# A change to a kernel

A Trainium2 kernel in Tile. Each change is traced through the code before it is run; then its result is given, and at the end why.

## The reference

~~~python
import numpy as np
import jax
import jax.numpy as jnp
def _softmax(x, axis=-1):
    return jax.nn.softmax(x, axis=axis)
def _gelu(x):
    return jax.nn.gelu(x, approximate=True)
def _silu(x):
    return jax.nn.silu(x)
def _sigmoid(x):
    return jax.nn.sigmoid(x)
def _layernorm(x, axis=-1, eps=1e-05):
    m = jnp.mean(x, axis=axis, keepdims=True)
    v = jnp.var(x, axis=axis, keepdims=True)
    return (x - m) / jnp.sqrt(v + eps)
def _scatter_add(tgt, idx, src, axis=0):
    return tgt.at[idx].add(src)
def _segment_sum(src, seg, n):
    return jax.ops.segment_sum(src, seg, n)
kernel_name = 'mk_xattn_ffn_d1_seqx_r8_828e6c'
def setup_inputs(seed: int=0):
    np.random.seed(seed)
    _w = jnp.asarray
    def _rec_inputs():
        import jax
        import jax.numpy as jnp
        _rk = jax.random.key(seed)
        x = 7.22e-05 + 1 * jax.random.normal(jax.random.fold_in(_rk, 1), (64, 128, 128), jnp.float32)
        _lenS = 128 - jax.random.randint(jax.random.fold_in(_rk, 7), (64,), 0, max(1, 128 // 4) + 1, jnp.int32)
        _lenS2 = 77 - jax.random.randint(jax.random.fold_in(_rk, 8), (64,), 0, max(1, 77 // 4) + 1, jnp.int32)
        _ctx_768P = jax.random.normal(jax.random.fold_in(_rk, 11), (64, 16, 96), jnp.float32)
        _ctx_768c = jax.random.dirichlet(jax.random.fold_in(_rk, 511), 0.3 * jnp.ones((16,), jnp.float32), (64, 77))
        _ctx_768t = jnp.einsum('bsk,bkd->bsd', _ctx_768c, _ctx_768P)
        _ctx_768t = _ctx_768t * jax.lax.rsqrt(jnp.mean(jnp.square(_ctx_768t)) + 1e-12) * 0.953939
        ctx_768 = 2.09791e-05 + 1.00001 * (_ctx_768t + 0.3 * jax.random.normal(jax.random.fold_in(_rk, 611), (64, 77, 96), jnp.float32))
        return (x, ctx_768)
    x, ctx_768 = _rec_inputs()
    def _L0_xattn_setup():
        import jax, jax.numpy as jnp
        import numpy as np
        NUM_HEADS = 16
        key = jax.random.key(seed)
        ks = jax.random.split(key, 8)
        dim, cond_dim = (128, 96)
        B, N, condN = (4, 256, 128)
        s = lambda k, shp, fan: jax.random.normal(k, shp, dtype=jnp.float32) * fan ** (-0.5)
        return {'x': jax.random.normal(ks[0], (B, N, dim), dtype=jnp.float32), 'cond': jax.random.normal(ks[1], (B, condN, cond_dim), dtype=jnp.float32), 'q_w': s(ks[2], (dim, dim), dim), 'q_b': jnp.zeros((dim,), jnp.float32), 'kv_w': s(ks[3], (cond_dim, 2 * dim), cond_dim), 'kv_b': jnp.zeros((2 * dim,), jnp.float32), 'proj_w': s(ks[4], (dim, dim), dim), 'proj_b': jnp.zeros((dim,), jnp.float32)}
    _L0_xattn_all = _L0_xattn_setup()
    _L0_xattn_in = {k: v for k, v in _L0_xattn_all.items() if k in ('q_w', 'q_b', 'kv_w', 'kv_b', 'proj_w', 'proj_b')}
    del _L0_xattn_all
    def _L0_ffn_setup():
        import jax, jax.numpy as jnp
        import numpy as np
        E = 8
        K = 2
        D = 128
        H = 4 * D
        EPS = 1e-05
        TEMP = 1.5
        key = jax.random.key(seed)
        ks = jax.random.split(key, 6)
        B, T = (2, 256)
        x = jax.random.normal(ks[0], (B, T, D), dtype=jnp.float32)
        gamma = jnp.ones((D,), dtype=jnp.float32)
        beta = jnp.zeros((D,), dtype=jnp.float32)
        router_w = jax.random.normal(ks[1], (E, D), dtype=jnp.float32) * 0.02
        W1 = jax.random.normal(ks[2], (E, D, H), dtype=jnp.float32) * 0.02
        W2 = jax.random.normal(ks[3], (E, H, D), dtype=jnp.float32) * 0.02
        return {'x': x, 'gamma': gamma, 'beta': beta, 'router_w': router_w, 'W1': W1, 'W2': W2}
    _L0_ffn_all = _L0_ffn_setup()
    _L0_ffn_in = {k: v for k, v in _L0_ffn_all.items() if k in ('gamma', 'beta', 'router_w', 'W1', 'W2')}
    del _L0_ffn_all
    return {'x': x, 'ctx_768': ctx_768, 'L0_xattn_q_w': _L0_xattn_in['q_w'], 'L0_xattn_q_b': _L0_xattn_in['q_b'], 'L0_xattn_kv_w': _L0_xattn_in['kv_w'], 'L0_xattn_kv_b': _L0_xattn_in['kv_b'], 'L0_xattn_proj_w': _L0_xattn_in['proj_w'], 'L0_xattn_proj_b': _L0_xattn_in['proj_b'], 'L0_ffn_gamma': _L0_ffn_in['gamma'], 'L0_ffn_beta': _L0_ffn_in['beta'], 'L0_ffn_router_w': _L0_ffn_in['router_w'], 'L0_ffn_W1': _L0_ffn_in['W1'], 'L0_ffn_W2': _L0_ffn_in['W2']}
def reference(x, ctx_768, L0_xattn_q_w, L0_xattn_q_b, L0_xattn_kv_w, L0_xattn_kv_b, L0_xattn_proj_w, L0_xattn_proj_b, L0_ffn_gamma, L0_ffn_beta, L0_ffn_router_w, L0_ffn_W1, L0_ffn_W2):
    import jax
    import jax.numpy as jnp
    def _L0_xattn_ref(x, cond, q_w, q_b, kv_w, kv_b, proj_w, proj_b):
        import jax, jax.numpy as jnp
        import numpy as np
        NUM_HEADS = 16
        B, N, C = x.shape
        condN = cond.shape[1]
        H = NUM_HEADS
        hd = C // H
        scale = hd ** (-0.5)
        q = (x @ q_w + q_b).reshape(B, N, H, hd).transpose(0, 2, 1, 3)
        kv = (cond @ kv_w + kv_b).reshape(B, condN, 2, H, hd)
        k = kv[:, :, 0].transpose(0, 2, 1, 3)
        v = kv[:, :, 1].transpose(0, 2, 1, 3)
        attn = jnp.einsum('bhnd,bhmd->bhnm', q * scale, k)
        attn = jax.nn.softmax(attn, axis=-1)
        out = jnp.einsum('bhnm,bhmd->bhnd', attn, v)
        out = out.transpose(0, 2, 1, 3).reshape(B, N, C)
        return out @ proj_w + proj_b
    def _L0_ffn_ref(x, gamma, beta, router_w, W1, W2):
        import jax, jax.numpy as jnp
        import numpy as np
        E = 8
        K = 2
        D = 128
        H = 4 * D
        EPS = 1e-05
        TEMP = 1.5
        res = x
        mu = jnp.mean(x, axis=-1, keepdims=True)
        var = jnp.mean(jnp.square(x - mu), axis=-1, keepdims=True)
        xn = (x - mu) * jax.lax.rsqrt(var + EPS) * gamma + beta
        logits = jnp.einsum('btd,ed->bte', xn, router_w)
        probs = jax.nn.softmax(logits / TEMP, axis=-1)
        w, idx = jax.lax.top_k(probs, K)
        wdense = jnp.sum(jax.nn.one_hot(idx, E, dtype=w.dtype) * w[..., None], axis=-2)
        h = jax.nn.silu(jnp.einsum('btd,edf->betf', xn, W1))
        y = jnp.einsum('betf,efd->betd', h, W2)
        out = jnp.einsum('bte,betd->btd', wdense, y)
        return out + res
    x = x + _L0_xattn_ref(_layernorm(x, axis=-1), ctx_768, L0_xattn_q_w, L0_xattn_q_b, L0_xattn_kv_w, L0_xattn_kv_b, L0_xattn_proj_w, L0_xattn_proj_b)
    x = x + _L0_ffn_ref(_layernorm(x, axis=-1), L0_ffn_gamma, L0_ffn_beta, L0_ffn_router_w, L0_ffn_W1, L0_ffn_W2)
    return x
_drawn_inputs = setup_inputs
def setup_inputs(seed=0):
    import zlib
    import numpy as np
    out = dict(_drawn_inputs(seed))
    spreads = {'L0_xattn_q_b': (0.0, 0.347),
     'L0_xattn_kv_b': (0.0, 0.1),
     'L0_xattn_proj_b': (0.0, 0.1),
     'L0_ffn_gamma': (1.0, 0.6),
     'L0_ffn_beta': (0.0, 0.8)}
    factors = {'L0_ffn_router_w': 8.0, 'L0_ffn_W1': 8.0, 'L0_ffn_W2': 8.0}
    for name, (base, spread) in spreads.items():
        noise = np.random.default_rng([zlib.crc32(name.encode()), seed]).standard_normal(out[name].shape)
        drawn = base * np.exp(spread * noise) if base else spread * noise
        out[name] = jnp.asarray(drawn.astype(out[name].dtype))
    for name, factor in factors.items():
        out[name] = (out[name] * factor).astype(out[name].dtype)
    return out
~~~

## The kernel

This version passes the check below. Parts that the changes do not touch are left out, as marked.

~~~python
from contextlib import ExitStack
import concourse.bass as bass
import concourse.tile as tile
from concourse import bass_utils, mybir
from concourse._compat import with_exitstack
from concourse.masks import make_identity, make_upper_triangular
F32 = mybir.dt.float32
F16 = mybir.dt.float16
I32 = mybir.dt.int32
AF = mybir.ActivationFunctionType
ALU = mybir.AluOpType
AX = mybir.AxisListType
PSUM = bass.MemoryType.PSUM
P = 128
NB = 64
NK = 77
NH = 16
HD = 8
CD = 96
NE = 8
HF = 512
G = 4
# ... lines 23 to 33 stand in the diff
def merge(*streams):
    order = [(t, n, f) for n, s in enumerate(streams) for t, f in s]
    order.sort(key=lambda o: (o[0], o[1]))
    for _, _, f in order:
        f()
def over(lo, hi, steps):
    n = len(steps)
    return [(lo + (hi - lo) * (i + 0.5) / n, f) for i, f in enumerate(steps)]
@with_exitstack
def kernel_body(ctx, tc, x, cond, q_w, q_b, kv_w, kv_b, proj_w, proj_b, gamma, beta, router_w, W1, W2, out):
    nc = tc.nc
    scale = float(HD) ** -0.5
    cp = ctx.enter_context(tc.tile_pool(name="const", bufs=1))
    p1 = ctx.enter_context(tc.tile_pool(name="p1", bufs=1))
    p2 = ctx.enter_context(tc.tile_pool(name="p2", bufs=2))
    p3 = ctx.enter_context(tc.tile_pool(name="p3", bufs=3))
    pools = {}
    for tag, n in [(t, n) for t, n in PS.items() if n]:
        pools[tag] = ctx.enter_context(tc.tile_pool(name=f"ps_{tag}", bufs=n, space=PSUM))
    def psum(use, shape, dt, name):
        tag = USE[use]
        return pools[tag].tile(shape, dt, tag=tag, name=name)
    xbt = x.rearrange("b p d -> p b d")
    cbt = cond.rearrange("b p d -> p b d")
    obt = out.rearrange("b p d -> p b d")
    ident = cp.tile([P, P], F32, name="ident")
    make_identity(nc, ident)
    ident16 = cp.tile([P, P], F16, name="ident16")
    nc.vector.tensor_copy(ident16, ident)
    tri = cp.tile([P, P], F16, name="tri")
    make_upper_triangular(nc, tri, val=1.0, diag=False)
    ones16 = cp.tile([P, P], F16, name="ones16")
    nc.vector.memset(ones16, 1.0)
    one1 = cp.tile([1, 1], F32, name="one1")
    nc.vector.memset(one1, 1.0)
    nhalf = cp.tile([P, 1], F32, name="nhalf")
    nc.vector.memset(nhalf, -0.5)
    onesb = cp.tile([P, 4, 32], F32, name="onesb")
# ... lines 72 to 81 stand in the diff
        nc.scalar.dma_start(out=t, in_=src)
        return t
    def brow(src, n, name):
        t = cp.tile([P, n], F32, name=name)
        nc.scalar.dma_start(out=t, in_=src.unsqueeze(0).broadcast_to([P, n]))
        return t
    wq = load([P, P], q_w, "wq")
    wkv = cp.tile([P, 2 * P], F32, name="wkv")
    nc.vector.memset(wkv[CD:P], 0.0)
    nc.scalar.dma_start(out=wkv[0:CD], in_=kv_w)
    nc.scalar.dma_start(out=wkv[CD : CD + 1], in_=kv_b.unsqueeze(0))
    wp = load([P, P], proj_w, "wp")
    qbr = load([1, P], q_b.unsqueeze(0), "qbr")
    rw = load([NE, P], router_w, "rw")
# ... lines 96 to 98 left out
    bps = psum("x", [P, 512], F32, "bps")
    nc.tensor.matmul(bps[:, 0:1], lhsT=qbr, rhs=one1, start=True, stop=True)
    qb = cp.tile([P, 1], F32, name="qb")
    nc.vector.tensor_copy(qb, bps[:, 0:1])
    mskc = cp.tile([P, 1], F32, name="mskc")
    nc.gpsimd.memset(mskc, 0.0)
    for h in range(NH):
        nc.gpsimd.affine_select(
            out=mskc, in_=mskc, compare_op=ALU.not_equal, fill=-1.0, base=-HD * h, pattern=[[0, 1]], channel_multiplier=1
        )
    kbds, qss = [], []
    for n in range(3):
        kbd = cp.tile([P, 4, 4, G * NK], F16, name=f"kbd{n}")
        nc.gpsimd.memset(kbd, 0.0)
        kbds.append(kbd)
        qss.append(cp.tile([P, 4, G * P], F16, name=f"qs{n}"))
    qt = cp.tile([P, 4, G * P], F16, name="qt")
    nc.vector.memset(qt[:, 3, :], 0.0)
    kt = cp.tile([P, 4, G * NK], F16, name="kt")
    nc.vector.tensor_copy(kt[:, 3, :], mskc.broadcast_to([P, G * NK]))
    qds = [nc.dram_tensor(f"q_rows_{n}", (P, 4, G * P), F16).ap() for n in range(2)]
    kds = [nc.dram_tensor(f"k_rows_{n}", (P, 4, G * NK), F16).ap() for n in range(2)]
    rps = psum("x", [P, 512], F32, "rps")
    nc.tensor.transpose(rps[:, 0:NE], rw, ident[0:NE, 0:NE])
    rwt = cp.tile([P, NE], F32, name="rwt")
    nc.vector.tensor_scalar(rwt, rps[:, 0:NE], WS, None, ALU.mult)
# ... lines 125 to 146 stand in the diff
        nc.gpsimd.memset(v, 0.0)
        vpads.append(v)
    pts, cts = [], []
    for i in range(NPT):
        t = cp.tile([P, 4, 4, P], F32, name=f"pt{i}")
        nc.gpsimd.memset(t[64:P], 0.0)
        pts.append(t)
    for i in range(3):
        t = cp.tile([P, G * NK], F32, name=f"ct{i}")
        nc.vector.memset(t[CD:P], 0.0)
        nc.vector.memset(t[CD : CD + 1], 1.0)
        cts.append(t)
    fr = {}
    def front(k):
        d = fr[k] = {}
        b0 = k * G
        def s_load():
            d["x"] = p2.tile([P, G, P], F32, tag="x", name=f"x_{k}")
            nc.sync.dma_start(out=d["x"], in_=xbt[:, b0 : b0 + G, :])
            d["c"] = p2.tile([NK, G, CD], F32, tag="c", name=f"c_{k}")
            nc.sync.dma_start(out=d["c"], in_=cbt[:, b0 : b0 + G, :])
        def s_ctx():
            ps = psum("x", [P, 512], F32, f"cps_{k}")
            for b in range(G):
                nc.tensor.transpose(ps[0:CD, b * NK : (b + 1) * NK], d["c"][:, b, :], ident[0:NK, 0:NK])
            d["ct"] = cts[k % 3]
            nc.scalar.copy(d["ct"][0:CD], ps[0:CD, 0 : G * NK])
# ... lines 174 to 190 left out
        def s_xt():
            ps = psum("x", [P, 512], F32, f"xps_{k}")
            for b in range(G):
                nc.tensor.transpose(ps[:, b * P : (b + 1) * P], d["xn"][:, b, :], ident)
            d["xt"] = p2.tile([P, G * P], F32, tag="xt", name=f"xt_{k}")
# ... lines 196 to 202 left out
        def s_q():
            t, dr = qt, qds[k % 2]
            ps = psum("x", [P, 512], F32, f"qps_{k}")
            nc.tensor.matmul(ps, lhsT=wq, rhs=d["xt"], start=True, stop=True)
# ... lines 207 to 211 left out
        def s_k():
            t, dr = kt, kds[k % 2]
            ps = psum("x", [P, 512], F32, f"kps_{k}")
# ... lines 215 to 224 left out
        def s_v():
            ps = psum("x", [P, 512], F32, f"vps_{k}")
# ... lines 227 to 234 left out
        def s_max(b, g):
            ps = psum("s", [P, 512], F32, f"sps_{k}_{b}_{g}")
            nc.tensor.matmul(
                ps[:, 0 : 4 * NK],
# ... lines 239 to 243 left out
            nc.vector.tensor_reduce(
                d["m"][:, :, g, b], ps[:, 0 : 4 * NK].rearrange("p (i c) -> p i c", c=NK), AX.X, ALU.max
            )
        def s_mt():
            ps = psum("x", [64, P], F16, f"mps_{k}")
            nc.tensor.transpose(ps, d["m"].rearrange("p i g b -> p (i g b)"), ident16)
            mt = p2.tile([64, P], F16, tag="mt", name=f"mt_{k}")
            nc.scalar.copy(mt, ps)
            for i in range(4):
                r = 32 * i + 3
                nc.sync.dma_start(
                    out=d["qs"][r : r + 1].rearrange("o g (b n) -> o (g b) n", n=P), in_=mt[16 * i : 16 * i + 16, :]
                )
        return dict(
            load=[s_load],
            ln=[s_ln],
            qkv=[s_xt, s_ctx, s_k, s_q],
            v=[s_v],
# ... lines 262 to 275 stand in the diff
            d = fr[k]
# ... lines 277 to 284 stand in the diff
            for g in range(4):
                nc.tensor.matmul(
                    ps[:, g, :],
                    lhsT=d["ks"][:, g, i, b * NK : (b + 1) * NK],
                    rhs=d["qs"][:, g, b * P : (b + 1) * P],
                    start=True,
                    stop=True,
                )
            nc.scalar.activation(e["pt", b][0:NK, i], ps, AF.Exp, scale=scale)
        def s_av(b):
            d = fr[k]
            ps = psum("av", [P, 2, P], F32, f"av_{k}_{b}")
            pt = e["pt", b]
            for w in range(2):
                for i in range(4):
                    for j in range(4):
                        nc.tensor.matmul(
                            ps[32 * j : 32 * j + 32, w, :],
# ... lines 303 to 309 left out
            rd = p2.tile([P, P], F32, tag="rd", name=f"rd_{k}_{b}")
            nc.vector.reciprocal(rd, ps[:, 0, :])
            e["ot", b] = p2.tile([P, P], F32, tag="ot", name=f"ot_{k}_{b}")
            nc.vector.tensor_tensor(e["ot", b], ps[:, 1, :], rd, ALU.mult)
        def s_pp(b):
            d = fr[k]
            pp = psum("pp", [P, 512], F32, f"pp_{k}_{b}")
            nc.tensor.matmul(pp[:, 0:P], lhsT=e["ot", b], rhs=wp, start=True, stop=True)
            nc.vector.tensor_tensor(e["x1"][:, b, :], pp[:, 0:P], d["xb"][:, b, :], ALU.add)
            nc.vector.bn_stats(e["st"][:, b, :], e["x1"][:, b, :])
        def s_ln():
            mv = p2.tile([P, G, 2], F32, tag="mv1", name=f"mv1_{k}")
            for b in range(G):
                nc.vector.bn_aggr(mv[:, b, :], e["st"][:, b, :])
            r = p2.tile([P, 6, G], F32, tag="r1", name=f"r1_{k}")
            nb_ = nhalf.broadcast_to([P, G])
            V = nc.vector
            mu, va = mv[:, :, 0], mv[:, :, 1]
            V.tensor_scalar(r[:, 2, :], va, EPS, None, ALU.add)
            with tc.high_priority(HP):
                nc.gpsimd.tensor_tensor(r[:, 0, :], r[:, 2, :], nb_, ALU.pow)
            V.tensor_tensor(r[:, 3, :], r[:, 0, :], va, ALU.mult)
            V.tensor_tensor(r[:, 3, :], r[:, 3, :], r[:, 0, :], ALU.mult)
            V.tensor_scalar(r[:, 3, :], r[:, 3, :], EPS, None, ALU.add)
            with tc.high_priority(HP):
                nc.gpsimd.tensor_tensor(r[:, 1, :], r[:, 3, :], nb_, ALU.pow)
            V.tensor_scalar(r[:, 2, :], r[:, 0, :], 1.0, None, ALU.add)
            V.scalar_tensor_tensor(r[:, 3, :], mu, -1.0, r[:, 0, :], ALU.mult, ALU.mult)
            V.tensor_tensor(r[:, 4, :], r[:, 0, :], r[:, 1, :], ALU.mult)
# ... lines 339 to 345 stand in the diff
            for b in range(G):
                x1 = e["x1"][:, b, :]
                nc.scalar.activation(
                    base[:, b, :], x1, AF.Identity, bias=r[:, 3, b : b + 1], scale=r[:, 2, b : b + 1]
                )
            with tc.high_priority(HP):
                nc.gpsimd.tensor_tensor(xf, xf, gab.unsqueeze(1).broadcast_to([P, G, P]), ALU.mult)
            with tc.high_priority(HP):
                nc.gpsimd.tensor_tensor(xf, xf, beb.unsqueeze(1).broadcast_to([P, G, P]), ALU.add)
# ... lines 355 to 361 stand in the diff
                    nc.tensor.transpose(ps[:, b, a, :], xs[:, b, a, :], ident16)
            xt = p2.tile([P, G, 2, P], F16, tag="xft", name=f"xft_{k}")
            nc.scalar.copy(xt, ps)
            pl = psum("f", [P, 512], F32, f"lgp_{k}")
            for b in range(G):
                o = pl[:, b * NE : (b + 1) * NE]
# ... lines 368 to 580 stand in the diff
    def put(lo, hi, fs):
        steps.append(over(lo, hi, fs))
    for k in range(NG):
        f, b_ = fronts[k], backs[k]
        s_ = float(k)
        put(s_ + AT["load"], s_ + AT["load"] + 0.1, f["load"])
        put(s_ + AT["ln"], s_ + AT["ln"] + 0.1, f["ln"])
        put(s_ + AT["qkv"], s_ + AT["qkv"] + 0.3, f["qkv"])
        put(s_ + AT["v"], s_ + AT["v"] + 0.1, f["v"])
        put(s_ + AT["mx"], s_ + AT["mx2"], f["mx"])
        put(s_ + AT["mt"], s_ + AT["mt"] + 0.05, f["mt"])
        put(s_ + AT["ln1"], s_ + AT["ln1"] + 0.1, b_["ln"])
        put(s_ + AT["lg"], s_ + AT["lg"], b_["lg"])
    for n in range(NB + 2):
        at = []
        for q in range(4):
            if n < NB:
                at.append(lambda n=n, q=q: backs[n // G]["st"](n % G, q))
            if q == 1 and 0 < n <= NB:
                at.append(lambda n=n: backs[(n - 1) // G]["av"]((n - 1) % G))
# ... lines 601 to 621 stand in the diff
    "ctx_768",
    "L0_xattn_q_w",
    "L0_xattn_q_b",
    "L0_xattn_kv_w",
    "L0_xattn_kv_b",
    "L0_xattn_proj_w",
    "L0_xattn_proj_b",
    "L0_ffn_gamma",
# ... lines 630 to 634 left out
_OUTS = [((NB, P, P), "float32")]
def kernel(**inputs):
# ... lines 637 to 643 left out
    for name in _INS:
        a = _np.ascontiguousarray(inputs[name])
        arrays[f"in_{name}_dram"] = a
        args.append(nc.dram_tensor(f"in_{name}_dram", a.shape, _mybir.dt.from_np(a.dtype), kind="ExternalInput").ap())
    for i, (shape, dtype) in enumerate(_OUTS):
        dt = _mybir.dt.from_np(_np.dtype(dtype))
        args.append(nc.dram_tensor(f"out_{i}_dram", shape, dt, kind="ExternalOutput").ap())
# ... lines 651 to 654 left out
~~~

## The check

Each version is built for the chip and then run in the instruction-level simulator with its race detector on. The run must end, and the outputs must be finite and agree with the reference within bounds. A version can fail by a data race, a semaphore race, a deadlock, NaN or inf, wrong values, a read of memory that it has not written, or a refusal by the build. The simulator fills memory that was never written with NaN and refuses most reads of bytes that still belong to an earlier tile. Tile gives a tile its slot at its first write; tiles of one tag take their slots in the order in which the code first writes them, while other ready work may be reordered; a deadlock over slots is found when the kernel is built.

## Change 1, to the kernel above

~~~diff
--- before.py
+++ after.py
@@ -23,11 +23,13 @@
 NG = NB // G
 EPS = 1e-5
 WS = 64.0
-CHUNKS = [3, 4, 4, 3, 2]
-NBASE = 10
-NXS = 7
+CHUNKS = [8, 7, 1]
+NBASE = 12
+NXS = 3
+NW = 4
+NX = 3
 NPT = 2
-AT = dict(load=-3.0, ln=-2.4, qkv=-1.7, v=-0.75, mx=-0.95, mx2=-0.25, mt=-0.2, ln1=1.35, lg=1.65, route=1.7, sc=1.6, fd=0.1, cd=1.0, tail=2.0)
+AT = dict(load=-3.0, ln=-2.4, qkv=-1.7, v=-0.75, mx=-0.95, mx2=-0.25, mt=-0.2, ln1=1.35, lg=1.65, route=1.7, sc=0.4, fd=0.1, pace=0.09, wl=3.0, xl=2.0, cg=0.02, cd=0.25)
 HP = 1
 PS = dict(av=1, s=3, mm=2, st=2)
 USE = dict(av="av", pp="mm", s="s", x="mm", f="mm", st="st", h="s", d="s", y="s")
@@ -72,10 +74,31 @@
     nc.vector.memset(onesb, 0.0)
     for i in range(4):
         nc.vector.memset(onesb[0:NK, i, 8 * i : 8 * i + 8], 1.0)
-    tmax = max(2 * G * c + 7 for c in CHUNKS)
+    ck, starts, chunk_of = {}, [], []
+    for c, n in enumerate(CHUNKS):
+        starts.append(sum(CHUNKS[:c]))
+        chunk_of += [c] * n
+        upto = [8 * i + 1 for i in range(n - 1)] + [8 * n + 7]
+        ck[c] = dict(n=n, cap=n * G * P + P, steps=[v - u for u, v in zip([0] + upto, upto)], xs={}, base={})
+    tmax = max(max(C["steps"]) for C in ck.values())
     io_e = cp.tile([P, NE], F32, name="io_e")
     nc.gpsimd.iota(io_e, pattern=[[-1, NE]], base=NE, channel_multiplier=0, allow_small_or_imprecise_dtypes=True)
-    io_t = cp.tile([1, tmax, NE], F32, name="io_t")
+    cbase, cdone = [], []
+    for c in range(len(CHUNKS)):
+        t = cp.tile([P, NE], F32, name=f"cbase{c}")
+        nc.gpsimd.iota(t, pattern=[[ck[c]["cap"], NE]], base=0, channel_multiplier=0, allow_small_or_imprecise_dtypes=True)
+        cbase.append(t)
+        t = cp.tile([P, NE + 1], F32, name=f"cdone{c}")
+        nc.gpsimd.iota(
+            t, pattern=[[ck[c]["cap"] // P, NE + 1]], base=0, channel_multiplier=0, allow_small_or_imprecise_dtypes=True
+        )
+        cdone.append(t)
+    io_tok = cp.tile([P, G], F32, name="io_tok")
+    nc.gpsimd.iota(io_tok, pattern=[[2 * P, G]], base=0, channel_multiplier=2, allow_small_or_imprecise_dtypes=True)
+    tri9 = cp.tile([P, NE + 1, NE + 1], F32, name="tri9")
+    nc.gpsimd.iota(tri9, pattern=[[1, NE + 1], [-1, NE + 1]], base=0, channel_multiplier=0, allow_small_or_imprecise_dtypes=True)
+    nc.vector.tensor_scalar(tri9, tri9, 0.0, None, ALU.is_ge)
+    io_t = cp.tile([P, tmax, NE], F32, name="io_t")
     nc.gpsimd.iota(io_t, pattern=[[1, tmax], [0, NE]], base=0, channel_multiplier=0, allow_small_or_imprecise_dtypes=True)
     def load(shape, src, name):
         t = cp.tile(shape, F32, name=name)
@@ -125,22 +148,31 @@
     rwh = cp.tile([P, 2, NE], F16, name="rwh")
     nc.vector.tensor_copy(rwh[:, 0, :], rwt)
     nc.vector.tensor_tensor(rwh[:, 1, :], rwt, rwh[:, 0, :], ALU.subtract)
-    w1t = nc.dram_tensor("w1_split", (NE * P, 2 * HF), F16).ap()
-    disp = [nc.dram_tensor(f"disp_{i}", (tmax * P, 2 * P), F16).ap() for i in range(2)]
-    ybuf = [nc.dram_tensor(f"yexp_{i}", (tmax * P, P), F32).ap() for i in range(2)]
-    zt = cp.tile([P, 2 * P], F16, name="zt")
+    wt = nc.dram_tensor("w_rows", (NE * P, 2 * HF), F32).ap()
+    disp = [nc.dram_tensor(f"disp_{c}", (NE * C["cap"] + 7 * P, P + 2), F32).ap() for c, C in ck.items()]
+    ytok = [nc.dram_tensor(f"ytok_{c}", (2 * C["n"] * G * P, P), F32).ap() for c, C in ck.items()]
+    zt = cp.tile([P, P + 2], F32, name="zt")
     nc.vector.memset(zt, 0.0)
+    nc.vector.memset(zt[:, P : P + 1], float(4 * NB * P))
     def prep_expert(e):
-        w32 = p3.tile([P, HF], F32, tag="w2", name=f"w32_{e}")
+        w32 = p2.tile([P, HF], F32, tag="w32", name=f"w32_{e}")
         nc.sync.dma_start(out=w32, in_=W1[e])
-        wh = p3.tile([P, 2, HF], F16, tag="w1", name=f"wh_{e}")
-        nc.scalar.activation(wh[:, 0, :], w32, AF.Copy, scale=WS)
-        nc.vector.scalar_tensor_tensor(wh[:, 1, :], w32, WS, wh[:, 0, :], ALU.mult, ALU.subtract)
-        nc.sync.dma_start(out=w1t[e * P : (e + 1) * P, :], in_=wh.rearrange("p a f -> p (a f)"))
-    def zero_disp(i):
+        wh = p2.tile([P, 2 * HF], F32, tag="w1", name=f"wh_{e}", bufs=NW)
+        w16 = wh[:, 0:HF].bitcast(F16)
         nc.sync.dma_start(
-            out=disp[i].rearrange("(t p) d -> p t d", p=P), in_=zt.unsqueeze(1).broadcast_to([P, tmax, 2 * P])
+            out=wh[:, HF : 2 * HF].rearrange("p (c d) -> p c d", d=P),
+            in_=W2[e].rearrange("(c f) d -> f c d", f=P),
         )
+        nc.scalar.activation(w16[:, 0:HF], w32, AF.Copy, scale=WS)
+        nc.vector.scalar_tensor_tensor(w16[:, HF : 2 * HF], w32, WS, w16[:, 0:HF], ALU.mult, ALU.subtract)
+        nc.sync.dma_start(out=wt[e * P : (e + 1) * P, :], in_=wh)
+    def zero_tail(c):
+        n = NE * ck[c]["cap"]
+        i = nc.sync.dma_start(
+            out=disp[c][n : n + 7 * P, :].rearrange("(t p) d -> p t d", p=P), in_=zt.unsqueeze(1).broadcast_to([P, 7, P + 2])
+        ).ins
+        tc.add_to_no_dep_group(f"sc{c}", i)
+        ck[c]["wr", 0] = [i]
     vpads = []
     for i in range(2):
         v = cp.tile([P, G, 4, 4, 32], F32, name=f"vpad{i}")
@@ -262,14 +294,6 @@
             mx=[lambda b=b, g=g: s_max(b, g) for b in range(G) for g in range(4)],
             mt=[s_mt],
         )
-    ck = {c: dict(nb=G * n, nt=2 * G * n + 7) for c, n in enumerate(CHUNKS)}
-    def chunk_tiles(c):
-        nb = ck[c]["nb"]
-        ck[c].update(
-            lg=p2.tile([P, nb, NE], F32, tag="lg", name=f"lg_{c}"),
-            xs={},
-            base={},
-        )
     def back(k, c, kc):
         e = {}
         def s_st(b, i):
@@ -277,8 +301,6 @@
             if i == 0:
                 e["pt", b] = pts[(k * G + b) % NPT]
                 if b == 0:
-                    if kc == 0:
-                        chunk_tiles(c)
                     e["x1"] = p2.tile([P, G, P], F32, tag="x1", name=f"x1_{k}")
                     e["st"] = p2.tile([P, G, 6], F32, tag="st1", name=f"st1_{k}")
             ps = psum("st", [NK, 4, P], F32, f"stp_{k}_{b}_{i}")
@@ -339,7 +361,8 @@
             V.tensor_tensor(r[:, 5, :], r[:, 3, :], r[:, 1, :], ALU.mult)
             xf = p2.tile([P, G, P], F32, tag="xf", name=f"xf_{k}")
             base = ck[c]["base"][kc] = p2.tile([P, G, P], F32, tag="base", name=f"base_{k}", bufs=NBASE)
-            xs = ck[c]["xs"][kc] = p2.tile([P, G, 2, P], F16, tag="xs", name=f"xs_{k}", bufs=NXS)
+            ck[c]["xs"][kc] = p2.tile([P, G, P + 2], F32, tag="xs", name=f"xs_{k}", bufs=NXS)
+            xs = ck[c]["xs"][kc][:, :, 0:P].bitcast(F16).rearrange("p b (a d) -> p b a d", a=2)
             for b in range(G):
                 x1 = e["x1"][:, b, :]
                 nc.scalar.activation(xf[:, b, :], x1, AF.Identity, bias=r[:, 5, b : b + 1], scale=r[:, 4, b : b + 1])
@@ -355,7 +378,7 @@
             nc.vector.tensor_copy(xs[:, :, 0, :], xf)
             nc.vector.tensor_tensor(xs[:, :, 1, :], xf, xs[:, :, 0, :], ALU.subtract)
         def s_lg():
-            xs = ck[c]["xs"][kc]
+            xs = ck[c]["xs"][kc][:, :, 0:P].bitcast(F16).rearrange("p b (a d) -> p b a d", a=2)
             ps = psum("f", [P, G, 2, P], F16, f"xfp_{k}")
             for b in range(G):
                 for a in range(2):
@@ -368,213 +391,241 @@
                 nc.tensor.matmul(o, lhsT=xt[:, b, 0, :], rhs=rwh[:, 0, :], start=True, stop=False)
                 nc.tensor.matmul(o, lhsT=xt[:, b, 0, :], rhs=rwh[:, 1, :], start=False, stop=False)
                 nc.tensor.matmul(o, lhsT=xt[:, b, 1, :], rhs=rwh[:, 0, :], start=False, stop=True)
-            nc.vector.tensor_copy(
-                ck[c]["lg"][:, kc * G : (kc + 1) * G, :].rearrange("p b e -> p (b e)"), pl[:, 0 : G * NE]
-            )
+            lg = ck[c]["lg", kc] = p2.tile([P, G, NE], F32, tag="lg", name=f"lg_{k}")
+            nc.vector.tensor_copy(lg.rearrange("p b e -> p (b e)"), pl[:, 0 : G * NE])
         return dict(st=s_st, av=s_av, pp=s_pp, ln=[s_ln], lg=[s_lg])
-    def route(c):
+    def route(k, c, kc):
         C = ck[c]
-        nb, nt = C["nb"], C["nt"]
         V = nc.vector
-        def t3(name, tag, dt=F32):
-            return p1.tile([P, nb, NE], dt, tag=tag, name=f"{name}_{c}")
-        def t2(name, dt=F32):
-            return p1.tile([P, nb], dt, tag=name, name=f"{name}_{c}")
+        def t4(name):
+            return p1.tile([P, 2, G, NE], F32, tag=name, name=f"{name}_{k}")
+        def t2(name, shape=(P, G), dt=F32):
+            return p1.tile(list(shape), dt, tag=name, name=f"{name}_{k}")
         def bc(a):
-            return a.unsqueeze(2).broadcast_to([P, nb, NE])
-        pref = io_e.unsqueeze(1).broadcast_to([P, nb, NE])
-        lg = C["lg"]
-        hot, pr = [], []
-        oh = p1.tile([P, 2, nb, NE], F32, tag="oh", name=f"oh_{c}")
-        mx = p1.tile([P, 2, nb], F32, tag="mx", name=f"mx_{c}")
-        cur = lg
+            return a.unsqueeze(2).broadcast_to([P, G, NE])
+        if kc == 0:
+            C["run"] = cbase[c][:, :]
+            C["done"] = cdone[c][:, :]
+        pref = io_e.unsqueeze(1).broadcast_to([P, G, NE])
+        lg = C["lg", kc]
+        oh, tmp, cur = t4("oh"), t4("tmp"), lg
+        mx, f2 = t2("mx", (P, 2, G)), t2("f2", (P, 2, G))
         for j in range(2):
             V.tensor_reduce(mx[:, j, :], cur, AX.X, ALU.max)
-            q = t3(f"q{j}", "ta")
+            q = tmp[:, j]
             V.tensor_tensor(q, cur, bc(mx[:, j, :]), ALU.is_ge)
             V.tensor_tensor(q, q, pref, ALU.mult)
-            f = t2(f"f{j}")
-            V.tensor_reduce(f, q, AX.X, ALU.max)
-            V.tensor_tensor(oh[:, j], q, bc(f), ALU.is_ge)
+            V.tensor_reduce(f2[:, j, :], q, AX.X, ALU.max)
+            V.tensor_tensor(oh[:, j], q, bc(f2[:, j, :]), ALU.is_ge)
             if j == 0:
-                cur = t3("cur", "tb")
+                cur = t2("cur", (P, G, NE))
                 V.scalar_tensor_tensor(cur, oh[:, 0], -1e30, lg, ALU.mult, ALU.add)
-        ex = t3("ex", "tc")
+        tail = C["xs"][kc][:, :, P : P + 2]
+        V.tensor_copy(tail[:, :, 1], f2[:, 0, :])
+        V.tensor_scalar(tail[:, :, 0], io_tok, float(2 * kc * G * P), None, ALU.add)
+        both = t2("both", (P, G, NE), F16)
+        V.tensor_tensor(both, oh[:, 0], oh[:, 1], ALU.add)
+        pr = psum("f", [P, 512], F32, f"rank_{k}")
+        n = G * NE
+        for b in range(G):
+            for a in range(b + 1):
+                nc.tensor.matmul(
+                    pr[:, b * NE : (b + 1) * NE], lhsT=ones16 if a < b else tri, rhs=both[:, a, :], start=a == 0, stop=a == b
+                )
+        for b in range(G):
+            nc.tensor.matmul(
+                pr[:, n : n + NE], lhsT=ones16, rhs=both[:, b, :], start=b == 0, stop=b == G - 1
+            )
+        pos = t2("pos", (P, G, NE))
+        V.tensor_tensor(
+            pos,
+            pr[:, 0:n].rearrange("p (b e) -> p b e", e=NE),
+            C["run"][:, 0:NE].unsqueeze(1).broadcast_to([P, G, NE]),
+            ALU.add,
+        )
+        run = p2.tile([P, NE], F32, tag="run", name=f"run_{k}")
+        V.tensor_tensor(run, C["run"][:, 0:NE], pr[:, n : n + NE], ALU.add)
+        C["run"] = run
+        V.tensor_tensor(tmp, oh, pos.unsqueeze(1).broadcast_to([P, 2, G, NE]), ALU.mult)
+        V.tensor_reduce(f2, tmp, AX.X, ALU.add)
+        idx = C["idx", kc] = p2.tile([P, 2, G], I32, tag="idx", name=f"idx_{k}")
+        V.tensor_copy(idx, f2)
+        ex = t2("ex", (P, G, NE))
         V.tensor_tensor(ex, lg, bc(mx[:, 0, :]), ALU.subtract)
         nc.scalar.activation(ex, ex, AF.Exp, scale=1.0 / (1.5 * WS))
+        last = kc == C["n"] - 1
+        N = C["steps"][kc]
+        ci = p1.tile([P, NE], I32, tag="ci", name=f"ci_{k}")
+        if last:
+            C["zrow"] = p2.tile([1, NE], I32, tag="zrow", name=f"zrow_{k}")
+            V.tensor_copy(C["zrow"], run[0:1, :])
+            V.tensor_scalar(ci, run, 127.0, None, ALU.add)
+        else:
+            V.tensor_copy(ci, run)
+        V.tensor_scalar(ci, ci, 7, None, ALU.arith_shift_right)
+        full = p1.tile([P, NE + 1], F32, tag="full", name=f"full_{k}")
+        V.tensor_copy(full[:, 0:NE], ci)
+        V.tensor_copy(full[:, NE : NE + 1], cdone[c][:, NE : NE + 1])
+        av = p1.tile([P, NE + 1], F32, tag="avl", name=f"avl_{k}")
+        V.tensor_tensor(av, full, C["done"], ALU.subtract)
+        sq = p1.tile([P, NE + 1, NE + 1], F32, tag="sq", name=f"sq_{k}")
+        V.tensor_tensor(sq, tri9, av.unsqueeze(1).broadcast_to([P, NE + 1, NE + 1]), ALU.mult)
+        cum = p1.tile([P, NE + 1], F32, tag="cum", name=f"cum_{k}")
+        V.tensor_reduce(cum, sq, AX.X, ALU.add)
+        cmp_ = p1.tile([P, tmax, NE], F32, tag="cmp", name=f"cmp_{k}")
+        cm = cmp_[:, 0:N, :]
+        V.tensor_tensor(cm, io_t[:, 0:N, :], cum[:, 0:NE].unsqueeze(1).broadcast_to([P, N, NE]), ALU.is_ge)
+        ef = p1.tile([P, tmax], F32, tag="ef", name=f"ef_{k}")
+        V.tensor_reduce(ef[:, 0:N], cm, AX.X, ALU.add)
+        sel = C["sel", kc] = p2.tile([P, 2, tmax], I32, tag="sel", name=f"sel_{k}", bufs=3)
+        es = C["es", kc] = p2.tile([P, tmax], F32, tag="es", name=f"es_{k}", bufs=3)
+        V.tensor_scalar(es[:, 0:N], ef[:, 0:N], -1.0, float(NE), ALU.mult, ALU.add)
+        V.tensor_scalar(sel[:, 0, 0:N], ef[:, 0:N], float(NE - 1), float(P), ALU.min, ALU.mult)
+        val = p1.tile([P, NE + 1], F32, tag="val", name=f"val_{k}")
+        V.tensor_tensor(val, full, cum, ALU.subtract)
+        dl = p1.tile([P, NE], F32, tag="dl", name=f"dl_{k}")
+        V.tensor_tensor(dl, val[:, 1 : NE + 1], val[:, 0:NE], ALU.subtract)
+        V.tensor_tensor(cm, cm, dl.unsqueeze(1).broadcast_to([P, N, NE]), ALU.mult)
+        V.tensor_reduce(ef[:, 0:N], cm, AX.X, ALU.add)
+        V.tensor_tensor(ef[:, 0:N], ef[:, 0:N], io_t[:, 0:N, 0], ALU.add)
+        V.tensor_scalar(sel[:, 1, 0:N], ef[:, 0:N], val[:, 0:1], float(P), ALU.add, ALU.mult)
+        if not last:
+            mc = p1.tile([P, NE + 1], F32, tag="mc", name=f"mc_{k}")
+            V.tensor_scalar(mc, cum, float(N), None, ALU.min)
+            done = p2.tile([P, NE + 1], F32, tag="done", name=f"done_{k}")
+            V.tensor_tensor(done, C["done"], mc, ALU.add)
+            V.tensor_tensor(done[:, 1:NE], done[:, 1:NE], mc[:, 0 : NE - 1], ALU.subtract)
+            V.tensor_copy(done[:, NE : NE + 1], cdone[c][:, NE : NE + 1])
+            C["done"] = done
         sm = t2("sm")
         V.tensor_reduce(sm, ex, AX.X, ALU.add)
         V.reciprocal(sm, sm)
-        C["w"] = p2.tile([P, 2, nb], F32, tag="w", name=f"w_{c}", bufs=3)
-        t = t3("t", "ta")
-        for j in range(2):
-            V.tensor_tensor(t, ex, oh[:, j], ALU.mult)
-            s = t2(f"s{j}")
-            V.tensor_reduce(s, t, AX.X, ALU.add)
-            V.scalar_tensor_tensor(C["w"][:, j, :], s, 1.0 / (2.0 * WS), sm, ALU.mult, ALU.mult)
-        both = t3("both", "both", F16)
-        V.tensor_tensor(both, oh[:, 0], oh[:, 1], ALU.add)
-        pr_ = psum("f", [P, 512], F32, f"rank_{c}")
-        bf = both.rearrange("p b e -> p (b e)")
-        n = nb * NE
-        nc.tensor.matmul(pr_[:, 0:n], lhsT=tri, rhs=bf, start=True, stop=True)
-        nc.tensor.matmul(pr_[:, 256 : 256 + n], lhsT=ones16, rhs=bf, start=True, stop=True)
-        ca, cb = t3("ca", "tb"), t3("cb", "td")
-        V.memset(ca[:, 0:1, :], 0.0)
-        tot = pr_[:, 256 : 256 + n].rearrange("p (b e) -> p b e", e=NE)
-        V.tensor_copy(ca[:, 1:nb, :], tot[:, 0 : nb - 1, :])
-        sft = 1
-        while sft < nb:
-            V.tensor_copy(cb[:, 0:sft, :], ca[:, 0:sft, :])
-            V.tensor_tensor(cb[:, sft:nb, :], ca[:, sft:nb, :], ca[:, 0 : nb - sft, :], ALU.add)
-            ca, cb = cb, ca
-            sft *= 2
-        cnt = p1.tile([P, NE], F32, tag="cnt", name=f"cnt_{c}")
-        V.tensor_tensor(cnt, tot[:, nb - 1, :], ca[:, nb - 1, :], ALU.add)
-        ci = p1.tile([P, NE], I32, tag="ci", name=f"ci_{c}")
-        V.tensor_scalar(ci, cnt, 127.0, None, ALU.add)
-        V.tensor_scalar(ci, ci, 7, None, ALU.arith_shift_right)
-        a, b = (p1.tile([P, NE], F32, tag=f"te{i}", name=f"te{i}_{c}") for i in range(2))
-        tl = p1.tile([P, NE], F32, tag="tl", name=f"tl_{c}")
-        V.tensor_copy(tl, ci)
-        V.tensor_copy(a, ci)
-        for s_ in (1, 2, 4):
-            V.tensor_copy(b[:, 0:s_], a[:, 0:s_])
-            V.tensor_tensor(b[:, s_:NE], a[:, s_:NE], a[:, 0 : NE - s_], ALU.add)
-            a, b = b, a
-        ss = p1.tile([P, NE], F32, tag="ss", name=f"ss_{c}")
-        V.tensor_tensor(ss, a, tl, ALU.subtract)
-        V.tensor_scalar(ss, ss, 128.0, None, ALU.mult)
-        pos = t3("pos", "te")
-        V.tensor_tensor(pos, pr_[:, 0:n].rearrange("p (b e) -> p b e", e=NE), ca, ALU.add)
-        V.tensor_tensor(pos, pos, ss.unsqueeze(1).broadcast_to([P, nb, NE]), ALU.add)
-        C["idx"] = p2.tile([P, 2, nb], I32, tag="idx", name=f"idx_{c}", bufs=3)
-        for j in range(2):
-            V.tensor_tensor(t, pos, oh[:, j], ALU.mult)
-            f = t2(f"pf{j}")
-            V.tensor_reduce(f, t, AX.X, ALU.add)
-            V.tensor_copy(C["idx"][:, j, :], f)
-        te = p1.tile([1, nt, NE], F32, tag="tcmp", name=f"tcmp_{c}")
-        V.tensor_tensor(te, io_t[:, 0:nt, :], a[0:1, :].unsqueeze(1).broadcast_to([1, nt, NE]), ALU.is_ge)
-        ef = p1.tile([1, nt], F32, tag="ef", name=f"ef_{c}")
-        V.tensor_reduce(ef, te, AX.X, ALU.add)
-        V.tensor_scalar(ef, ef, float(NE - 1), None, ALU.min)
-        C["eid"] = p2.tile([1, nt], I32, tag="eid", name=f"eid_{c}")
-        V.tensor_copy(C["eid"], ef)
-    def scatter(c):
-        S = []
+        V.tensor_tensor(tmp, oh, ex.unsqueeze(1).broadcast_to([P, 2, G, NE]), ALU.mult)
+        V.tensor_reduce(f2, tmp, AX.X, ALU.add)
+        w = C["w", kc] = p2.tile([P, 2, G], F32, tag="w", name=f"w_{k}", bufs=NG)
+        V.scalar_tensor_tensor(w, f2, 1.0 / (2.0 * WS), sm.unsqueeze(1).broadcast_to([P, 2, G]), ALU.mult, ALU.mult)
+    def scatter(k, c, kc):
         C = ck[c]
+        W = f"sc{c}"
         def one(b, j):
             i = nc.gpsimd.indirect_dma_start(
-                out=disp[c % 2][0 : C["nt"] * P, :],
-                out_offset=bass.IndirectOffsetOnAxis(ap=C["idx"][:, j, b : b + 1], axis=0),
-                in_=C["xs"][b // G][:, b % G].rearrange("p a d -> p (a d)"),
+                out=disp[c][0 : NE * C["cap"], :],
+                out_offset=bass.IndirectOffsetOnAxis(ap=C["idx", kc][:, j, b : b + 1], axis=0),
+                in_=C["xs"][kc][:, b, :],
                 in_offset=None,
             ).ins
-            if b or j:
-                tc.declare_no_dep(i, group=f"sc{c}", reason="every slot is written by one token")
-            tc.add_to_no_dep_group(f"sc{c}", i)
-        for b in range(C["nb"]):
-            for j in range(2):
-                S.append(lambda b=b, j=j: one(b, j))
-        return S
-    def ffn(c):
-        S = []
+            tc.declare_no_dep(i, group=W, reason="every slot is written by one token")
+            tc.declare_no_dep(i, group=f"ld{c}", reason="loads before this read full tiles of earlier tokens")
+            tc.add_to_no_dep_group(W, i)
+            tc.add_to_no_dep_group(f"{W}_{kc}", i)
+            C.setdefault(("wr", kc), []).append(i)
+        return [lambda b=b, j=j: one(b, j) for b in range(G) for j in range(2)]
+    def pad(c):
         C = ck[c]
-        nt = C["nt"]
-        e = {}
-        def s_w(t):
-            ev = nc.sync.value_load(C["eid"][0:1, t : t + 1], min_val=0, max_val=NE - 1)
-            e["w1", t] = p3.tile([P, 2, 4, P], F16, tag="w1", name=f"w1_{c}_{t}")
-            nc.sync.dma_start(out=e["w1", t].rearrange("p a c f -> p (a c f)"), in_=w1t[bass.ds(ev * P, P), :])
-            e["w2", t] = p3.tile([P, 4, P], F32, tag="w2", name=f"w2_{c}_{t}")
-            nc.sync.dma_start(
-                out=e["w2", t], in_=W2.rearrange("e f d -> (e f) d")[bass.ds(ev * HF, HF), :].rearrange("(c f) d -> f c d", f=P)
+        W = f"sc{c}"
+        kc = C["n"] - 1
+        def one(e):
+            r = nc.sync.value_load(C["zrow"][0:1, e : e + 1], min_val=0, max_val=NE * C["cap"] - P)
+            i = nc.sync.dma_start(out=disp[c][bass.ds(r, P), :], in_=zt).ins
+            tc.declare_no_dep(i, group=W, reason="rows past the last token of an expert")
+            tc.declare_no_dep(i, group=f"ld{c}", reason="loads before this read full tiles")
+            tc.add_to_no_dep_group(W, i)
+            tc.add_to_no_dep_group(f"{W}_{kc}", i)
+            C.setdefault(("wr", kc), []).append(i)
+        return [lambda e=e: one(e) for e in range(NE)]
+    sync_dep = mybir.DependencyInfo(mybir.DependencyClass.Sync, mybir.DependencyReason.DATA)
+    ft = []
+    for c in range(len(CHUNKS)):
+        u = 0
+        for kc, n in enumerate(ck[c]["steps"]):
+            for t in range(n):
+                ft.append(dict(c=c, kc=kc, t=t, n=len(ft), end=(kc == ck[c]["n"] - 1 and t == n - 1)))
+    def ffn(F):
+        c, kc, t, n = F["c"], F["kc"], F["t"], F["n"]
+        C = ck[c]
+        hi = (NE * C["cap"] // P + 7) * P
+        e = F
+        def s_w():
+            ev = nc.sync.value_load(C["sel", kc][0:1, 0, t : t + 1], min_val=0, max_val=(NE - 1) * P)
+            e["w"] = p2.tile([P, 2 * HF], F32, tag="w1", name=f"w1_{n}", bufs=NW)
+            nc.sync.dma_start(out=e["w"], in_=wt[bass.ds(ev, P), :])
+        def s_x():
+            rv = nc.sync.value_load(C["sel", kc][0:1, 1, t : t + 1], min_val=0, max_val=hi - P)
+            e["xd"] = p2.tile([P, P + 2], F32, tag="xd", name=f"xd_{n}", bufs=NX)
+            i = nc.sync.dma_start(out=e["xd"], in_=disp[c][bass.ds(rv, P), :]).ins
+            for q in range(kc + 1, C["n"]):
+                tc.declare_no_dep(i, group=f"sc{c}_{q}", reason="a full tile of earlier tokens")
+            if t == 0:
+                for q in range(kc + 1):
+                    for w in C.get(("wr", q), []):
+                        tc.add_manual_dep(i, w.name, sync_dep, reason="rows of the tile")
+            tc.add_to_no_dep_group(f"ld{c}", i)
+        def s_t():
+            ps = psum("d", [P, 2, P], F16, f"dps_{n}")
+            x16 = e["xd"][:, 0:P].bitcast(F16)
+            for a in range(2):
+                nc.tensor.transpose(ps[:, a, :], x16[:, a * P : (a + 1) * P], ident16)
+            e["yi"] = p2.tile([P, 1], I32, tag="yi", name=f"yi_{n}", bufs=4)
+            nc.vector.scalar_tensor_tensor(
+                e["yi"], e["xd"][:, P + 1 : P + 2], C["es", kc][:, t : t + 1], e["xd"][:, P : P + 1], ALU.not_equal, ALU.add
             )
-        def s_x(u):
-            n = min(4, nt - u)
-            e["xd", u] = p2.tile([P, 4, 2 * P], F16, tag="xd", name=f"xd_{c}_{u}")
-            nc.sync.dma_start(
-                out=e["xd", u][:, 0:n, :], in_=disp[c % 2][u * P : (u + n) * P, :].rearrange("(t p) d -> p t d", p=P)
-            )
-        def s_t(t):
-            if t == 0:
-                for u in range(min(3, nt)):
-                    s_w(u)
-                s_x(0)
-            if t + 3 < nt:
-                s_w(t + 3)
-            if t % 4 == 0 and t + 4 < nt:
-                s_x(t + 4)
-            xd = e["xd", t - t % 4]
-            ps = psum("d", [P, 2, P], F16, f"dps_{c}_{t}")
-            for a in range(2):
-                nc.tensor.transpose(ps[:, a, :], xd[:, t % 4, a * P : (a + 1) * P], ident16)
-            e["xt", t] = p2.tile([P, 2, P], F16, tag="dxt", name=f"dxt_{c}_{t}")
-            nc.scalar.copy(e["xt", t], ps)
-        def s_h(t):
-            w1 = e["w1", t]
-            xt = e["xt", t]
-            h = psum("h", [P, 4, P], F32, f"h_{c}_{t}")
+            e["xt"] = p2.tile([P, 2, P], F16, tag="dxt", name=f"dxt_{n}")
+            nc.scalar.copy(e["xt"], ps)
+        def s_h():
+            w1 = e["w"][:, 0:HF].bitcast(F16).rearrange("p (a c f) -> p a c f", a=2, f=P)
+            xt = e["xt"]
+            h = psum("h", [P, 4, P], F32, f"h_{n}")
             for f in range(4):
                 nc.tensor.matmul(h[:, f, :], lhsT=w1[:, 0, f, :], rhs=xt[:, 0, :], start=True, stop=False)
                 nc.tensor.matmul(h[:, f, :], lhsT=w1[:, 0, f, :], rhs=xt[:, 1, :], start=False, stop=False)
                 nc.tensor.matmul(h[:, f, :], lhsT=w1[:, 1, f, :], rhs=xt[:, 0, :], start=False, stop=True)
-            th = p2.tile([P, 4, P], F32, tag="th", name=f"th_{c}_{t}")
+            th = p2.tile([P, 4, P], F32, tag="th", name=f"th_{n}")
             nc.scalar.activation(th, h, AF.Tanh, scale=0.5 / WS)
-            e["hs", t] = p2.tile([P, 4, P], F32, tag="hs", name=f"hs_{c}_{t}")
-            nc.vector.scalar_tensor_tensor(e["hs", t], th, 1.0, h, ALU.add, ALU.mult)
-        def s_y(t):
-            hs = e["hs", t]
-            w2 = e["w2", t]
-            if t % 4 == 0:
-                e["ys"] = p2.tile([P, 4, P], F32, tag="ys", name=f"ys_{c}_{t}")
-            ps = psum("y", [P, P], F32, f"yps_{c}_{t}")
+            e["hs"] = p2.tile([P, 4, P], F32, tag="hs", name=f"hs_{n}")
+            nc.vector.scalar_tensor_tensor(e["hs"], th, 1.0, h, ALU.add, ALU.mult)
+        def s_y():
+            w2 = e["w"][:, HF : 2 * HF].rearrange("p (c d) -> p c d", d=P)
+            ps = psum("y", [P, P], F32, f"yps_{n}")
             for f in range(4):
-                nc.tensor.matmul(ps, lhsT=hs[:, f, :], rhs=w2[:, f, :], start=(f == 0), stop=(f == 3))
-            ys = e["ys"]
-            nc.scalar.copy(ys[:, t % 4, :], ps)
-            if t % 4 == 3 or t == nt - 1:
-                n = t % 4 + 1
-                t0 = t - t % 4
-                nc.sync.dma_start(
-                    out=ybuf[c % 2][t0 * P : (t0 + n) * P, :].rearrange("(t p) d -> p t d", p=P), in_=ys[:, 0:n, :]
-                )
-        def nop():
-            pass
-        for t in range(nt + 2):
-            S.append((lambda t=t: s_t(t)) if t < nt else nop)
-            S.append((lambda t=t: s_h(t - 1)) if 0 < t <= nt else nop)
-            S.append((lambda t=t: s_y(t - 2)) if t > 1 else nop)
-        return S
+                nc.tensor.matmul(ps, lhsT=e["hs"][:, f, :], rhs=w2[:, f, :], start=(f == 0), stop=(f == 3))
+            ys = p2.tile([P, P], F32, tag="ys", name=f"ys_{n}", bufs=NX)
+            nc.scalar.copy(ys, ps)
+            rows = 2 * C["n"] * G * P
+            i = nc.gpsimd.indirect_dma_start(
+                out=ytok[c],
+                out_offset=bass.IndirectOffsetOnAxis(ap=e["yi"], axis=0),
+                in_=ys,
+                in_offset=None,
+                bounds_check=rows - 1,
+                oob_is_err=False,
+            ).ins
+            tc.declare_no_dep(i, group=f"y{c}", reason="every row goes to a slot of its own")
+            tc.add_to_no_dep_group(f"y{c}", i)
+        return dict(w=s_w, x=s_x, t=s_t, h=s_h, y=s_y)
     def combine(c):
         S = []
         C = ck[c]
         e = {}
-        def one(b):
-            if b % G == 0:
-                e["o"] = p2.tile([P, G, P], F32, tag="o", name=f"o_{c}_{b}")
-            g = p2.tile([P, 2, P], F32, tag="g", name=f"g_{c}_{b}", bufs=4)
-            for j in range(2):
-                nc.gpsimd.indirect_dma_start(
-                    out=g[:, j, :],
-                    out_offset=None,
-                    in_=ybuf[c % 2][0 : C["nt"] * P, :],
-                    in_offset=bass.IndirectOffsetOnAxis(ap=C["idx"][:, j, b : b + 1], axis=0),
-                )
-            t = p2.tile([P, P], F32, tag="cmb", name=f"cmb_{c}_{b}")
-            w = C["w"]
-            nc.vector.scalar_tensor_tensor(t, g[:, 0, :], w[:, 0, b : b + 1], C["base"][b // G][:, b % G, :], ALU.mult, ALU.add)
-            nc.vector.scalar_tensor_tensor(e["o"][:, b % G, :], g[:, 1, :], w[:, 1, b : b + 1], t, ALU.mult, ALU.add)
-            if b % G == G - 1:
-                bb = starts[c] * G + b - G + 1
-                nc.sync.dma_start(out=obt[:, bb : bb + G, :], in_=e["o"])
-        for b in range(C["nb"]):
-            S.append(lambda b=b: one(b))
+        def s_g(kc):
+            e["g", kc] = p2.tile([P, G, 2, P], F32, tag="g", name=f"g_{c}_{kc}")
+            nc.sync.dma_start(
+                out=e["g", kc].rearrange("p b j d -> p b (j d)"),
+                in_=ytok[c][2 * kc * G * P : 2 * (kc + 1) * G * P, :].rearrange("(b p j) d -> p b (j d)", p=P, j=2),
+            )
+        def s_o(kc, b):
+            if b == 0:
+                e["o"] = p2.tile([P, G, P], F32, tag="o", name=f"o_{c}_{kc}")
+            g, w = e["g", kc][:, b], C["w", kc]
+            t = p2.tile([P, P], F32, tag="cmb", name=f"cmb_{c}_{kc}_{b}")
+            nc.vector.scalar_tensor_tensor(t, g[:, 0, :], w[:, 0, b : b + 1], C["base"][kc][:, b, :], ALU.mult, ALU.add)
+            nc.vector.scalar_tensor_tensor(e["o"][:, b, :], g[:, 1, :], w[:, 1, b : b + 1], t, ALU.mult, ALU.add)
+            if b == G - 1:
+                b0 = (starts[c] + kc) * G
+                nc.sync.dma_start(out=obt[:, b0 : b0 + G, :], in_=e["o"])
+        for kc in range(C["n"]):
+            S.append(lambda kc=kc: s_g(kc))
+            S += [lambda kc=kc, b=b: s_o(kc, b) for b in range(G)]
         return S
-    starts = [sum(CHUNKS[:c]) for c in range(len(CHUNKS))]
-    ends = [starts[c] + CHUNKS[c] - 1 for c in range(len(CHUNKS))]
-    chunk_of = [c for c, n in enumerate(CHUNKS) for _ in range(n)]
     fronts = [front(k) for k in range(NG)]
     backs = [back(k, chunk_of[k], k - starts[chunk_of[k]]) for k in range(NG)]
     steps = []
@@ -601,21 +652,35 @@
             if q == 0 and n > 1:
                 at.append(lambda n=n: backs[(n - 2) // G]["pp"]((n - 2) % G))
         put(n / G, (n + 1) / G, at)
-    put(0.0, 0.3, [lambda i=i: zero_disp(i) for i in range(2)])
-    put(0.3, 2.3, [lambda e=e: prep_expert(e) for e in range(NE)])
-    route_at = [ends[c] + AT["route"] for c in range(len(CHUNKS))]
-    sc_len = [AT["sc"] * CHUNKS[c] / 4.0 for c in range(len(CHUNKS))]
-    f_at = []
-    for c in range(len(CHUNKS)):
-        f_at.append(max([route_at[c] + sc_len[c] + AT["fd"]] + [t + 0.3 for t in f_at[-1:]]))
-    f_at.append(f_at[-1] + AT["tail"])
-    for c in range(len(CHUNKS)):
-        r = route_at[c]
-        put(r, r, [lambda c=c: route(c)])
-        put(r + 0.02, r + 0.02 + sc_len[c], scatter(c))
-        put(f_at[c], f_at[c + 1], ffn(c))
-        e_ = f_at[c + 1] + 0.02
-        put(e_, e_ + AT["cd"] * CHUNKS[c] / 4.0, combine(c))
+    put(0.0, 0.3, [lambda i=i: zero_tail(i) for i in range(len(CHUNKS))])
+    put(0.3, 2.0, [lambda e=e: prep_expert(e) for e in range(NE)])
+    avail = {}
+    for k in range(NG):
+        c = chunk_of[k]
+        kc = k - starts[c]
+        r = k + AT["route"]
+        put(r, r, [lambda k=k, c=c, kc=kc: route(k, c, kc)])
+        put(r + 0.02, r + 0.02 + AT["sc"], scatter(k, c, kc))
+        if kc == ck[c]["n"] - 1:
+            put(r + 0.03, r + 0.05, pad(c))
+        avail[c, kc] = r
+    p = -1e9
+    for F in ft:
+        S = ffn(F)
+        a = avail[F["c"], F["kc"]]
+        p = max(a + AT["sc"] + AT["fd"], p + AT["pace"])
+        d = AT["pace"]
+        pw = max(a + 0.01, p - AT["wl"] * d)
+        px = max(a + 0.03 + AT["sc"], p - AT["xl"] * d)
+        put(pw, pw, [S["w"]])
+        put(px, px, [S["x"]])
+        put(p, p, [S["t"]])
+        put(p + d * 1.01, p + d * 1.01, [S["h"]])
+        put(p + d * 2.02, p + d * 2.02, [S["y"]])
+        if F["end"]:
+            q = p + 2.1 * d + AT["cg"]
+            n = CHUNKS[F["c"]]
+            put(q, q + AT["cd"] * n, combine(F["c"]))
     merge(*steps)
 _INS = [
     "x",
~~~

### Trace

1. Hunks in order.
- Constants: CHUNKS [8,7,1], NBASE 12, NXS 3, NW 4, NX 3, new AT.
- Setup: `ck` with `cap`, `steps`; iota constants `cbase`, `cdone`, `io_tok`, `tri9`; `io_t` on 128 partitions.
- DRAM: `wt`, per-chunk `disp` (130 fp32 a row), `ytok`; `zt` with a marker column; `prep_expert` on tags w32, w1; `zero_tail` replaces `zero_disp`.
- `chunk_tiles` and its call removed.
- `xs` becomes [P,G,130] fp32, viewed as fp16; `lg` per group.
- `route` per group, with `run`, `done`, `sel`, `es`, `idx`, `w`; PSUM `rank_k` on tag mm.
- `scatter`, `pad`, `ffn`, `combine` rewritten with no-dep groups and manual edges.
- Schedule by `avail` and `pace`.

2. Sizes. `upto` for n=8 is 1,9,…,49,71, so steps are [1,8,8,8,8,8,8,22]. n=7 gives [1,8,8,8,8,8,22], n=1 gives [15]. tmax is 22. cap is 4224, 3712, 640, or 33, 29, 5 tiles per expert. Does the last step cover everything? Earlier steps take only full tiles. After group kc there are 1024(kc+1) assignments over 8 experts. The partial remainders sum to a multiple of 128 below 1024, at most 896, so at least 8(kc+1)−7 = 8kc+1 tiles are full, which equals `upto[kc]`. No filler tile is used before the last step. The ceilings total at most 8n+7. In the last step at most 7 fillers are needed, because the ceilings total at least 8n; they come from tiles `cdone[NE]`+0..6, the 7 tiles `zero_tail` writes. The counts agree.

3. PSUM `rank_k`. Five groups share one bank, each opening with `start=True`. The Trainium skill, PSUM — Partial Sum Buffer, states that a first matmul clears the bank's bits but not its data, and that matmuls complete in program order. Group b runs a=0..b to its stop before b+1 starts, so no group is open when another clears. Columns 0..39 fit the bank. `pos` and `run` each take one PSUM input.

4. Tile selection. `ef` counts experts with cum ≤ t. The telescoped sum gives val[ef]+t = full[ef]−cum[ef]+t = done[ef]+(t−cum[ef−1]), the next unprocessed tile. For ef=8, av[8]=0 because `done[NE]` is reset from `cdone`, so the row is cdone[8]+(t−cum[7]). `done` gains mc[e]−mc[e−1]; `tri9` = i−j ≥ 0 is the inclusive prefix. cap is a multiple of 128, so the shift by 7 of `run` is exact.

5. `yi`. tail[1] = 8−e_first and es = 8−e_tile, so `not_equal` gives j, and the row is 2(kc·512+b·128+p)+j. `s_g` reads `(b p j)`, the same order. Padding rows carry 4·64·128 = 32768, above every `bounds_check`, and are dropped. Each token lands in two processed tiles, so `ytok` is fully written by scatters that `s_g` follows as an ordinary read after write.

6. `pad`. zrow = e·cap+count, count ≤ n·512, so the 128 rows end at or before (e+1)·cap. They are disjoint from all scattered rows and cover the rest of the last partial tile. `xs` columns 128 and 129 are written in `route` before the scatter reads them.

7. Timing of `s_x` against the writes it needs. Scatter k spans r+0.02..r+0.42 and px ≥ r+0.43, so all eight writes of group kc are traced first. The load at t=0 carries the manual edges. Are tiles t>0 ordered? With no `declare_no_dep` against `sc{c}_{kc}` or earlier groups, the tracked read after write on `disp[c]` stays, and all loads issue from the same sync queue behind the t=0 load that waited. The removed edges concern only later groups. Run of the clock for chunk 0: kc=0 has r=1.7, p=2.2, px=2.13. kc=1 has r=2.7, p=3.2..3.83, last px=3.65, before scatter 2 at 3.72. So groups `sc0_{q}` are empty when named there. In the last step of chunk 0, the range `kc+1..n` is empty. Chunk 1, kc=1 onward, lags behind: chunk 0 ends at p=9.2+21·0.09=11.09, c1 kc0 at 11.18, px=11.0, after scatter of kc=1 (10.72..11.12) has begun. There the declaration does act, on rows that are disjoint.

8. The manual edge. The call is `tc.add_manual_dep(i, w.name, …)` with i the load and w the write. The sibling `issue_after` adds an edge from the later instruction to the earlier one, which fits first argument = waiter. Read that way the load waits for the writes. The opposite reading would form a cycle with the tracked edge.

9. `prep_expert` against `s_w`. The eight steps span 0.3..2.0, last at 1.89. First `s_w`: pw = max(1.71, 2.2−0.27) = 1.93. All of `wt` is written in trace order before the first read. The margin is 0.04 but positive. `wh` is written whole: fp16 halves 0..1023 and fp32 columns 512..1023.

10. Slots of tag w1 (4). s_w(n) at p−0.27; tile n−4 is released by s_y at p−0.36+0.182 = p−0.178, later in trace order. Does that block? s_w(n) sits on the sync queue waiting for s_y(n−4), which needs s_x(n−4) at p−0.54, already issued. s_x(n−1) at p−0.27 and earlier are not behind a cycle. Slots are given by the scheduler as work becomes ready, and the release needs nothing behind s_w(n). xd (3): s_x(n) at p−0.18, release of n−3 at p−0.27. yi (4): released at p−0.178, before p.

11. Slots of sel, es (3). Chunk 0's last group k=7 is read until 11.09. Routes 8, 9 at 9.7, 10.7 take the other slots; route 10 at 11.7 reuses slot of k=7. Route 11 at 12.7 needs k=8 (done 11.18); route 12 at 13.7 needs k=9 (11.27..11.9). Route 15 needs k=12, done by 15. All released in time. The reads by `value_load` on the sync queue must count as accesses, as `eid` did; `zrow` has two slots over three chunks, far apart.

12. Slots of base (12). Combine 0 starts at 11.09+0.189+0.02 = 11.30 and spans 2.0, five steps a group of 0.25. Base k is written at k+1.4. k=12 at 13.4 needs base 0, freed by 11.55. k=11 at 12.4 is the twelfth. No wait. `xs` (3), `idx` (2) and `lg` (2) are freed within the group's own period.

13. `run` and `done` (2 slots): run k reads run k−1 and reuses the slot of k−2. Across chunks the source is `cbase`. Closed.

14. Space. base grows 20→24 KiB, xs drops 14→6.1, w1+w2 12→16 plus w32 4, g 4→8, xd 4→1.5, ys 4→1.5, large route tiles shrink; net about +5 KiB. The total cannot be formed from the printed lines.

15. Operands. `e["yi"]` is int32 from fp32 inputs on VectorE, all SBUF at partition 0. The shift is int32 to int32, kept from before. The indirect DMAs issue from GpSimd without cast; valid destination indices are unique, and the repeated 32768 is out of bounds and skipped.

16. Weighing. No certain fault appears. The riskiest new access is the dynamic load `disp[c][bass.ds(rv, P), :]` beside unordered scatters and pads; it is closed by the full-tile count of step 2 and by `tc.add_manual_dep`. A pad against earlier loads touches only rows past the last token, outside any full tile. Remaining risk is a race report on `disp` or a build refusal. The forecast is a pass.

Verdict before the run: it passes the check (chance of passing: 60 in 100).

### Result

The version passed the check.

## Why change 1 passed

A near version produced NaN or inf:

~~~text
NonfiniteError: disp_0 has 16640 nan elements, 100%
~~~

From that version to this one:

~~~diff
--- before.py
+++ after.py
@@ -97,8 +97,6 @@
     nc.gpsimd.iota(io_tok, pattern=[[2 * P, G]], base=0, channel_multiplier=2, allow_small_or_imprecise_dtypes=True)
     tri9 = cp.tile([P, NE + 1, NE + 1], F32, name="tri9")
-    nc.gpsimd.memset(tri9, 1.0)
-    nc.gpsimd.affine_select(
-        out=tri9, in_=tri9, compare_op=ALU.is_ge, fill=0.0, base=0, pattern=[[P, NE + 1], [-1, NE + 1]], channel_multiplier=0
-    )
+    nc.gpsimd.iota(tri9, pattern=[[1, NE + 1], [-1, NE + 1]], base=0, channel_multiplier=0, allow_small_or_imprecise_dtypes=True)
+    nc.vector.tensor_scalar(tri9, tri9, 0.0, None, ALU.is_ge)
     io_t = cp.tile([P, tmax, NE], F32, name="io_t")
     nc.gpsimd.iota(io_t, pattern=[[1, tmax], [0, NE]], base=0, channel_multiplier=0, allow_small_or_imprecise_dtypes=True)
@@ -558,7 +556,8 @@
             for q in range(kc + 1, C["n"]):
                 tc.declare_no_dep(i, group=f"sc{c}_{q}", reason="a full tile of earlier tokens")
-            for q in range(kc + 1):
-                for w in C.get(("wr", q), []):
-                    tc.add_manual_dep(i, w.name, sync_dep, reason="rows of the tile")
+            if t == 0:
+                for q in range(kc + 1):
+                    for w in C.get(("wr", q), []):
+                        tc.add_manual_dep(i, w.name, sync_dep, reason="rows of the tile")
             tc.add_to_no_dep_group(f"ld{c}", i)
         def s_t():
~~~

The most fragile place is the tile choice in `route`. It needs `cum` to be the inclusive prefix of `av`, so that `ef` names an expert with a full tile left and `val[ef]+t` equals done[ef]+(t−cum[ef−1]). The rule comes from the code. It is kept by the iota with `pattern=[[1, NE + 1], [-1, NE + 1]]` followed by `is_ge` 0.0, which makes `tri9[i,j]` 1 exactly where i ≥ j.

The near version used `pattern=[[P, NE + 1], [-1, NE + 1]]`, which tests 128·i−j ≥ 0. Row 0 keeps only j=0, and rows 1 to 8 keep all nine columns. So cum[0] = av[0], and every later `cum` is the total. Each tile with av[0] ≤ t < total then goes to expert 1, at tile full[1]−total+t. If experts 0 and 1 have no full tile yet, the one tile of chunk 0's first step (t = 0) is tile 33−total, at the end of expert 0's region, where no scatter has written (example not run).

The message counts 16640 = 128·130 elements, 100% NaN: one whole tile of `disp_0`, the size of the load in `s_x`, the only printed read of `disp`. The message does not name the instruction. The other hunk, `if t == 0`, only drops manual edges from the loads with t > 0 and adds no write, so it is not what removes the NaN. On a chip that load would return stale bytes (not run).

The trace in hindsight. Step 4 decided it ("`tri9` = i−j ≥ 0 is the inclusive prefix"), together with the full-tile count of step 2.

Step 7 is false in "Chunk 1, kc=1 onward, lags behind": only the load of kc=0 (px=11.0) is traced after a later group's scatter has begun. The last load of kc=1 is at 11.72, before the first scatter of kc=2 at 11.745, and kc=2 starts on time at p=12.2.

Step 14 is false in "net about +5 KiB": its items give +4−7.9+8+4−2.5−2.5 = +3.1 KiB before the route tiles.

Step 15 is false in "the repeated 32768": pad rows of an expert tile have tail 0 and `es` ≠ 0, so the index is 32769. Filler tiles give 32768. Both are out of bounds.

Steps 7 and 8 rested on guesses about dependency tracking and the argument order of `tc.add_manual_dep`; step 14 on left-out lines. The pass settles these for the build and the simulator only.

To carry over. Where a mask made by `iota` or `affine_select` drives a prefix sum that picks DRAM rows at run time, evaluate its pattern at a few (i, j) by hand. Then confirm that every row it can select has a writer before the load.
